# A change to a kernel

A Trainium2 kernel in raw Bass. Each change is traced through the code before it is run; then its result is given, and at the end why.

## The inputs

From the reference program:

~~~python
kernel_name = 'mk_conv_seq_d1_conv_nhwc768_r4_406329'
_drawn_inputs = setup_inputs
def setup_inputs(seed: int=0):
    np.random.seed(seed)
    _w = jnp.asarray
    def _rec_inputs():
        import jax
        import jax.numpy as jnp
        _gk = jax.random.key(seed)
        x = -0.0002221 + 1 * jax.random.normal(jax.random.fold_in(_gk, 1), (8, 16, 16, 192), jnp.float32)
        return x
    x = _rec_inputs()
    def _L0_conv_setup():
        import jax, jax.numpy as jnp
        import numpy as np
        B, H, W, C = (8, 16, 16, 192)
        HEADS = 12
        KD = C // HEADS
        WS = 14
        MLP_DIM = 768
        EPS = 1e-06
        def layer_norm(x, g, b):
            mu = jnp.mean(x, axis=-1, keepdims=True)
            var = jnp.var(x, axis=-1, keepdims=True)
            return (x - mu) * jax.lax.rsqrt(var + EPS) * g + b
        key = jax.random.key(seed)
        ks = jax.random.split(key, 10)
        s = 0.02
        return {'x': jax.random.normal(ks[0], (B, H, W, C), jnp.float32), 'ln1_g': jnp.ones((C,), jnp.float32), 'ln1_b': jnp.zeros((C,), jnp.float32), 'qkv_w': jax.random.normal(ks[1], (C, 3 * C), jnp.float32) * s, 'qkv_b': jnp.zeros((3 * C,), jnp.float32), 'proj_w': jax.random.normal(ks[2], (C, C), jnp.float32) * s, 'proj_b': jnp.zeros((C,), jnp.float32), 'rel_h': jax.random.normal(ks[3], (2 * WS - 1, KD), jnp.float32) * s, 'rel_w': jax.random.normal(ks[4], (2 * WS - 1, KD), jnp.float32) * s, 'ln2_g': jnp.ones((C,), jnp.float32), 'ln2_b': jnp.zeros((C,), jnp.float32), 'mlp_w1': jax.random.normal(ks[5], (C, MLP_DIM), jnp.float32) * s, 'mlp_b1': jnp.zeros((MLP_DIM,), jnp.float32), 'mlp_w2': jax.random.normal(ks[6], (MLP_DIM, C), jnp.float32) * s, 'mlp_b2': jnp.zeros((C,), jnp.float32)}
    _L0_conv_all = _L0_conv_setup()
    _L0_conv_in = {k: v for k, v in _L0_conv_all.items() if k in ('ln1_g', 'ln1_b', 'qkv_w', 'qkv_b', 'proj_w', 'proj_b', 'rel_h', 'rel_w', 'ln2_g', 'ln2_b', 'mlp_w1', 'mlp_b1', 'mlp_w2', 'mlp_b2')}
    del _L0_conv_all
    return {'x': x, 'L0_conv_ln1_g': _L0_conv_in['ln1_g'], 'L0_conv_ln1_b': _L0_conv_in['ln1_b'], 'L0_conv_qkv_w': _L0_conv_in['qkv_w'], 'L0_conv_qkv_b': _L0_conv_in['qkv_b'], 'L0_conv_proj_w': _L0_conv_in['proj_w'], 'L0_conv_proj_b': _L0_conv_in['proj_b'], 'L0_conv_rel_h': _L0_conv_in['rel_h'], 'L0_conv_rel_w': _L0_conv_in['rel_w'], 'L0_conv_ln2_g': _L0_conv_in['ln2_g'], 'L0_conv_ln2_b': _L0_conv_in['ln2_b'], 'L0_conv_mlp_w1': _L0_conv_in['mlp_w1'], 'L0_conv_mlp_b1': _L0_conv_in['mlp_b1'], 'L0_conv_mlp_w2': _L0_conv_in['mlp_w2'], 'L0_conv_mlp_b2': _L0_conv_in['mlp_b2']}
def setup_inputs(seed=0):
    import zlib
    import numpy as np
    out = dict(_drawn_inputs(seed))
    spreads = {'L0_conv_ln1_g': (1.0, 0.6),
     'L0_conv_ln1_b': (0.0, 0.8),
     'L0_conv_qkv_b': (0.0, 0.283),
     'L0_conv_proj_b': (0.0, 0.1),
     'L0_conv_ln2_g': (1.0, 0.6),
     'L0_conv_ln2_b': (0.0, 0.8),
     'L0_conv_mlp_b1': (0.0, 0.279),
     'L0_conv_mlp_b2': (0.0, 0.1)}
    factors = {'L0_conv_qkv_w': 6.735, 'L0_conv_rel_h': 8.0, 'L0_conv_rel_w': 8.0}
    for name, (base, spread) in spreads.items():
        noise = np.random.default_rng([zlib.crc32(name.encode()), seed]).standard_normal(out[name].shape)
        drawn = base * np.exp(spread * noise) if base else spread * noise
        out[name] = jnp.asarray(drawn.astype(out[name].dtype))
    for name, factor in factors.items():
        out[name] = (out[name] * factor).astype(out[name].dtype)
    return out
~~~

## The kernel

This version passes the check below. Parts that the changes do not touch are left out, as marked.

~~~python
from contextlib import ExitStack
import concourse.bass as bass
from concourse import mybir
F32 = mybir.dt.float32
F32R = mybir.dt.float32r
ACT = mybir.ActivationFunctionType
ALU = mybir.AluOpType
AX = mybir.AxisListType
B, H, W, C = 8, 16, 16, 192
HEADS = 12
KD = C // HEADS
WS = 14
MLP = 768
EPS = 1e-6
NIMG = H * W
T = B * NIMG
P = 128
NT = T // P
CHUNK = 512
NCH = T // CHUNK
WIN = WS * WS
HALF = WIN // 2
SIDE = WS * (W - WS)
REST = NIMG - WIN
MAIN = B * WIN
PAIR = 2 * REST
NP = B // 2
PADS = T
KCOLS = T + WIN
R_BIAS = 3 * KD
R_MASK = R_BIAS + 4 * WS
R_MAX = R_MASK + 6
ROWS = R_MAX + 2
MASKED = -1.0e30
A8 = 8
# ... lines 36 to 43 stand in the diff
    first = 4 * (group % 2) + group // 2
    return first, first + 2
def rest(ap):
    return ap[:, MAIN:T].rearrange("p (i t) -> p i t", i=B)
def window_attention_block(nc, x, qkv_w, proj_w, mlp_w1, mlp_w2, vectors, rows, rel, kconst, qconst, selector, ident_in, out):
    x_tiles = x.rearrange("b h w c -> (b h w) c").rearrange("(t p) c -> p t c", p=P)
    out_tiles = out.rearrange("b h w c -> (b h w) c").rearrange("(t p) c -> p t c", p=P)
    with ExitStack() as ctx:
# ... lines 52 to 56 left out
                n = 4
                for k in shape[1:]:
                    n *= k
                at += -(-n // 32) * 32
            assert at <= nc.sbuf_usable_end, (at, nc.sbuf_usable_end)
            return at, placed
# ... lines 63 to 73 stand in the diff
        split, (hl0, hl1, hl2, bias8, bias4) = room(
            end, ("hl0", [P, 2, T]), ("hl1", [P, 2, KCOLS]), ("hl2", [P, 2, KCOLS]), ("bias8", [P, 2, 2, T]),
            ("bias4", [P, 2, T]))
        hl = (hl0, hl1, hl2)
        hi, lo = [a[:, 0] for a in hl], [a[:, 1] for a in hl]
        bias = (bias8[:, 0], bias8[:, 1], bias4)
        late, (xres, xn2, h2h, h2l, h2s, full0, full1, gl, w10, w10h, w10l, w11, w11s, w11l, w2t, wp0, wp1, on0, rb, sel) = room(
            end, ("xres", [P, NT, C]), ("xn2", [P, NT, C]), ("h2h", [P, 2, CHUNK], F32R), ("h2l", [P, 2, CHUNK], F32R),
# ... lines 82 to 84 left out
            ("wp0", [P, C]), ("wp1", [C - P, C]), ("on0", [P, T]), ("rb", [P, 2, C]), ("sel", [A8, P]))
        assert late <= split
        gl_at = end + 2 * 4 * NT * C + 3 * 8 * CHUNK + 2 * 4 * CHUNK
        _, (xt, ht0, ht1, xf0, xf2, xf1, wq0, wq1, relc) = room(
            split, ("xt", [P, 2, 4, C]), ("ht0", [P, T]), ("ht1", [C - P, T]), ("xf0", [P, T]), ("xf2", [P, T]),
            ("xf1", [P, T]), ("wq0", [P, 3 * C]), ("wq1", [C - P, 3 * C]), ("relc", [P, 2, 2 * WS - 1]))
        _, (reld8, reld4) = room(split, ("reld8", [P, 2, 2 * WS - 1, A8]), ("reld4", [P, 2, 2 * WS - 1, HEADS - A8]))
        htw = (bias8[:, 0, 0], bias8[:, 1, 0])
        _, (qop2, kop2, pm, ppad, prest, osb, ot0, ot1) = room(
            split, ("qop2", [ROWS, T], F32R), ("kop2", [ROWS, KCOLS], F32R), ("pm", [HALF, 2, 2, 2 * WIN]),
            ("ppad", [HALF, 2, B * REST]), ("prest", [PAIR, B * REST]), ("osb", [P, 2, QUAD]),
            ("ot0", [P, T]), ("ot1", [C - P, T]))
        _, (on1,) = room(split, ("on1", [C - P, T]))
        rd = nc.alloc_sbuf_tensor_at("rd", [A8, 2, T], F32, offset=gl_at)
        qop, kop = (qop0, qop1, qop2), (kop0, kop1, kop2)
        xf = (xf0, xf1, xf2)
        s = {n: sem(n) for n in (
            "w_in", "rel_in", "rel_zero", "x0_in", "x1_in", "x2_in", "x3_in", "kst_in", "qst_in", "ops_const", "bs_ready", "v_ones",
            "var_ready", "std_ready", "rstd_ready", "xn_ready", "tp_done", "ht0_ready", "ht1_ready",
            "proj_done", "xf_ready", "hi_ready", "lo_ready", "bias_done", "bhi_ready", "blo_ready",
# ... lines 105 to 113 stand in the diff
        x_in = [s["x0_in"], s["x1_in"], s["x2_in"], s["x3_in"]]
        G1A, B1A, G1B, B1B, G2A, B2A, G2B, B2B = range(8)
        BQKV = 8
        BM1 = 11
        SCL = 17
        def place(h):
            if h < A8:
                return (0, KD * h), (1, KD * h)
            return (2, KD * (h - A8)), (2, 64 + KD * (h - A8))
        def bias_views(v):
            kind, b = v // 4, v % 4
            r0, r1 = (0, 112) if kind < 2 else (0, 56) if kind == 2 else (64, 120)
            bank = ps[r0:r1, 4 + v % 4, :].rearrange("p (j i t) -> p j i t", j=4, i=B)
            n = min(4, WS - 4 * b)
            def places(part):
                main = bias[min(kind, 2)][r0:r1, part]
                r = rest(main)
                main = main[:, 0:MAIN].rearrange("p (i h w) -> p i h w", i=B, h=WS)
                side = r[:, :, 0:SIDE].rearrange("p i (h w) -> p i h w", h=WS)
                low = r[:, :, SIDE:REST].rearrange("p i (h w) -> p i h w", w=W)
                if kind % 2 == 0:
                    main, side, low = (a.rearrange("p i h w -> p h i w") for a in (main, side, low))
                    return main[:, 4 * b:4 * b + n], side[:, 4 * b:4 * b + n], low
                main, side, low = (a.rearrange("p i h w -> p w i h") for a in (main, side, low))
                return main[:, 4 * b:4 * b + n], low[:, 4 * b:4 * b + 4], side
            if kind % 2 == 0:
                src = (bank[:, 0:n, :, 0:WS], bank[:, 0:n, :, WS:W], bank[:, 2:4])
# ... lines 141 to 152 stand in the diff
        block = ctx.enter_context(nc.Block())
        @block.sync
        def _(sp):
            def load_x(c):
                sp.dma_start(xt[:, c % 2], x_tiles[:, 4 * c:4 * c + 4, :]).then_inc(x_in[c], 16)
            load_x(0)
            sp.dma_start(ident[:], ident_in).then_inc(s["w_in"], 16)
            sp.dma_start(vec[:], vectors).then_inc(s["w_in"], 16)
            load_x(1)
            for wt, r0, r1 in ((wq0, 0, P), (wq1, P, C)):
                for d0, s0, n in ((0, 0, P), (P, C, P), (2 * P, P, C - P), (2 * P + C - P, C + P, 2 * C - P)):
                    sp.dma_start(wt[:, d0:d0 + n], qkv_w[r0:r1, s0:s0 + n]).then_inc(s["w_in"], 16)
            sp.dma_start(vbias[:], rows[0:1, :].to_broadcast([P, C])).then_inc(s["w_in"], 16)
            sp.dma_start(kst[R_BIAS:ROWS, :], kconst).then_inc(s["kst_in"], 16)
            sp.dma_start(kst[0:ROWS - R_MASK, :], qconst).then_inc(s["kst_in"], 16)
            for j in range(A8):
                sp.dma_start(relc[KD * j:KD * (j + 1)], rel).then_inc(s["rel_in"], 16)
            def lay_constants(slot):
                k, q = kop[slot].bitcast(F32), qop[slot].bitcast(F32)
                for dst, n, c0, w in ((0, B, 0, WIN), (MAIN, NP, WIN, PAIR), (PADS, 1, WIN + PAIR, WIN)):
                    sp.dma_start(k[R_BIAS:ROWS, dst:dst + n * w].rearrange("p (i t) -> p i t", i=n),
                                 kst[R_BIAS:ROWS, c0:c0 + w].unsqueeze(1).to_broadcast([ROWS - R_BIAS, n, w])
                                 ).then_inc(const_in[slot], 16)
                for dst, c0, w in ((0, 0, 2 * WIN), (MAIN, 2 * WIN, PAIR)):
                    sp.dma_start(q[R_MASK:ROWS, dst:dst + NP * w].rearrange("p (i t) -> p i t", i=NP),
                                 kst[0:ROWS - R_MASK, c0:c0 + w].unsqueeze(1).to_broadcast([ROWS - R_MASK, NP, w])
                                 ).then_inc(const_in[slot], 16)
            def load_operands(h):
                (tq, rq), (tk, rk) = place(h)
                q, k, sl = qop[h % RING].bitcast(F32), kop[h % RING].bitcast(F32), op_in[h % RING]
                if h >= RING:
                    sp.wait_ge(s["st_done"], 6 * (h - RING + 1))
                if h == 0:
                    sp.wait_ge(s["lo_ready"], 18)
                    sp.wait_ge(s["hi_ready"], 18)
                    sp.wait_ge(s["pads_ready"], 4)
                src = hl[tq][rq:rq + KD, :, 0:T]
                sp.dma_start(q[0:2 * KD], src).then_inc(sl, 16)
                sp.dma_start(q[2 * KD:R_BIAS], src[:, 0]).then_inc(sl, 16)
                src = hl[tk][rk:rk + KD]
                sp.dma_start(k[0:2 * KD], src[:, 0:1].to_broadcast([KD, 2, KCOLS])).then_inc(sl, 16)
                sp.dma_start(k[2 * KD:R_BIAS], src[:, 1]).then_inc(sl, 16)
                if h == 0:
                    sp.wait_ge(s["bhi_ready"], 8)
                    sp.wait_ge(s["blo_ready"], 8)
                if h == A8:
                    sp.wait_ge(s["bhi_ready"], 16)
                    sp.wait_ge(s["blo_ready"], 16)
                if h < A8:
                    sp.dma_start(q[R_BIAS:R_MASK], bias8[h:h + A8 * (WS - 1) + 1:A8]).then_inc(sl, 16)
                else:
                    n = HEADS - A8
                    for a_ in range(2):
                        r0 = 64 * a_ + h - A8
                        for l in range(2):
                            sp.dma_start(q[R_BIAS + 2 * a_ + l:R_MASK:4], bias4[r0:r0 + n * (WS - 1) + 1:n, l]).then_inc(sl, 16)
            sp.wait_ge(s["kst_in"], 32)
            lay_constants(0)
            for c in range(2, NCH):
                sp.wait_ge(s["tp_done"], 2 * (c - 1))
# ... lines 213 to 216 left out
            sp.wait_ge(s["bhi_ready"], 16)
            sp.wait_ge(s["blo_ready"], 16)
            lay_constants(2)
            for h in range(HEADS):
                if h + 2 < HEADS:
                    load_operands(h + 2)
                if h == HEADS - 3:
                    for n in range(HEADS - RING, HEADS):
                        sp.wait_ge(op_in[n % RING], operands_loaded(n))
                    for dst, src in ((w10[:], mlp_w1[0:P]), (w11[0:C - P], mlp_w1[P:C]), (w11[C - P:P], mlp_w1[P:C]),
                                     (sel[:], selector), (rb[:, 0], rows[1:2, :].to_broadcast([P, C])),
                                     (rb[:, 1], rows[2:3, :].to_broadcast([P, C])),
                                     (w2t[:], mlp_w2.rearrange("(m p) c -> p m c", p=P)),
                                     (wp0[:], proj_w[0:P]), (wp1[:], proj_w[P:C])):
                        sp.dma_start(dst, src).then_inc(s["late_in"], 16)
                    for t in range(0, NT, 4):
                        sp.dma_start(xres[:, t:t + 4], x_tiles[:, t:t + 4]).then_inc(s["late_in"], 16)
# ... lines 234 to 239 stand in the diff
                sp.wait_ge(s["y_ready"], t // 2 + 1)
                sp.dma_start(out_tiles[:, t:t + 2], xn2[:, t:t + 2]).then_inc(s["y_out"], 16)
            sp.wait_ge(s["y_out"], 16 * (NT // 2))
        @block.gpsimd
        def _(pool):
            g = nc.gpsimd
            n_chain = [0]
            def after(ins):
                n_chain[0] += 1
                ins.then_inc(s["chain_pool"], 1)
                pool.wait_ge(s["chain_pool"], n_chain[0])
            def normalise(c):
                pool.wait_ge(x_in[c], 16)
                pool.wait_ge(s["rstd_ready"], c + 1)
                for k in range(4):
                    t = 4 * c + k
                    g.tensor_scalar(xt[:, c % 2, k], xt[:, c % 2, k], rstd[:, t:t + 1], nmr[:, t:t + 1],
                                    ALU.mult, ALU.add).then_inc(s["xn_ready"], 1)
            def split_lo(m, c):
                pool.wait_ge(s["hi_ready"], 3 * c + m + 1)
                n = slice(2 * c * WIN, 2 * (c + 1) * WIN)
                g.tensor_tensor(lo[m][:, n].rearrange("p (i h w) -> p i h w", i=2, h=WS).bitcast(F32R),
                                natural(xf[m], 2 * c, 2)[:, :, 0:WS, 0:WS],
                                hi[m][:, n].rearrange("p (i h w) -> p i h w", i=2, h=WS),
                                ALU.subtract).then_inc(s["lo_ready"], 1)
# ... lines 265 to 272 left out
            pool.wait_ge(s["rel_in"], 16 * A8)
            pool.wait_ge(s["tp_done"], 2 * NCH)
            for d, nh in ((reld8, A8), (reld4, HEADS - A8)):
                g.tensor_tensor(d[:].rearrange("p a r j -> p (a r) j"),
                                relc[:].rearrange("p a r -> p (a r)").unsqueeze(2).to_broadcast([P, 2 * (2 * WS - 1), nh]),
                                vec[:, 24:24 + nh].unsqueeze(1).to_broadcast([P, 2 * (2 * WS - 1), nh]),
                                ALU.mult).then_inc(s["reld_ready"], 1)
            pool.wait_ge(s["bs_ready"], 1)
            def pads(m, n):
                b_ = bs[:, m:m + 1].to_broadcast([P, WIN])
                g.tensor_copy(hi[m][:, PADS:KCOLS].bitcast(F32R), b_).then_inc(s["pads_ready"], 1)
                pool.wait_ge(s["pads_ready"], 2 * n + 1)
                g.tensor_tensor(lo[m][:, PADS:KCOLS].bitcast(F32R), b_, hi[m][:, PADS:KCOLS],
                                ALU.subtract).then_inc(s["pads_ready"], 1)
            pads(1, 0)
# ... lines 288 to 299 stand in the diff
                g.tensor_tensor(xres[:, 4 * c:4 * c + 4], xres[:, 4 * c:4 * c + 4],
                                rb[:, 0:1].to_broadcast([P, 4, C]), ALU.add).then_inc(s["xpb_ready"], 1)
            for t in range(NT):
                if t % (NT // 2) == 0:
                    pool.wait_ge(s["st2_rstd"], t // (NT // 2) + 1)
                g.tensor_scalar(xn2[:, t], xres[:, t], rstd[:, t:t + 1], nmr[:, t:t + 1],
                                ALU.mult, ALU.add).then_inc(s["xn2_ready"], 1)
                if t % 4 == 3:
                    c = t // 4
                    pool.wait_ge(s["xn2_ready"], t + 1)
                    g.tensor_tensor(xres[:, 4 * c:4 * c + 4], xres[:, 4 * c:4 * c + 4],
                                    rb[:, 1:2].to_broadcast([P, 4, C]), ALU.add).then_inc(s["xb2_ready"], 1)
        @block.scalar
        def _(act):
            a = nc.scalar
            def std_of(c):
                act.wait_ge(s["var_ready"], c + 1)
                a.activation(std[:, 4 * c:4 * c + 4], var[:, 4 * c:4 * c + 4], ACT.Sqrt).then_inc(s["std_ready"], 1)
            def channels0(c):
                act.wait_ge(s["tp_done"], 2 * c + 1)
                a.activation(ht0[:, c * CHUNK:(c + 1) * CHUNK], ps[:, c % 2, :], ACT.Identity,
                             scale=vec[:, G1A:G1A + 1], bias=vec[:, B1A:B1A + 1]).then_inc(s["ht0_ready"], 1)
            def unit(m, c):
                u = 3 * c + m
                act.wait_ge(s["proj_done"], u + 1)
                a.activation(xf[m][:, c * CHUNK:(c + 1) * CHUNK], ps[:, 4 + u % 4, :], ACT.Identity,
                             scale=vec[:, SCL + m:SCL + m + 1], bias=bs[:, m:m + 1]).then_inc(s["xf_ready"], 1)
# ... lines 327 to 334 left out
                for m in range(3):
                    unit(m, c)
            act.wait_ge(s["v_done"], 10)
            for v in range(16):
                act.wait_ge(s["bias_done"], v + 1)
# ... lines 340 to 354 stand in the diff
                if h == 0 and gi == 0:
                    act.wait_ge(s["blo_ready"], 16)
                b0 = 2 + 2 * (n % 2)
                if gi < 4:
                    k = 4 * h + gi
                    if k >= 2:
                        act.wait_ge(s["pv_done"], 6 * ((k - 2) // 4) + (k - 2) % 4 + 1)
                    a.activation(pm[:, gi % 2], ps[0:HALF, b0:b0 + 2, 0:2 * WIN], ACT.Exp).then_inc(s["exp_done"], 1)
                elif gi == 4:
                    if h:
                        act.wait_ge(s["pv_done"], 6 * h)
                    a.activation(ppad[:], ps[0:HALF, b0:b0 + 2, 0:B * REST], ACT.Exp).then_inc(s["exp_done"], 1)
                else:
                    a.activation(prest[:], ps[0:PAIR, b0, 0:B * REST], ACT.Exp).then_inc(s["exp_done"], 1)
            def main_output(h):
                if h >= 2:
                    act.wait_ge(o_in[h % 2], 5 * 16 * (h // 2))
                act.wait_ge(s["pv_done"], 6 * h + 4)
                a.copy(osb[:, h % 2, 0:2 * WIN], ps[:, 6, 0:2 * WIN]).then_inc(s["osb_ready"], 1)
# ... lines 374 to 387 stand in the diff
                n = slice(NT // 2 * k, NT // 2 * (k + 1))
                act.wait_ge(s["st2_var"], k + 1)
                a.activation(std[:, n], var[:, n], ACT.Sqrt).then_inc(s["st2_std"], 1)
            def second_channels(c):
                if c >= 2:
                    act.wait_ge(s["m1_done"], 6 * (c - 1))
                act.wait_ge(s["tp2_done"], 2 * c + 1)
                a.activation(h2h[:, c % 2], ps[:, 6 + c % 2, :], ACT.Identity,
                             scale=vec[:, G2A:G2A + 1], bias=vec[:, B2A:B2A + 1]).then_inc(s["h2h_ready"], 1)
                act.wait_ge(s["tp2_done"], 2 * c + 2)
                a.activation(h2s[0:C - P, c % 2], ps[0:C - P, c % 2, :], ACT.Identity,
                             scale=vec[0:C - P, G2B:G2B + 1], bias=vec[0:C - P, B2B:B2B + 1]).then_inc(s["h2h_ready"], 1)
            second_channels(0)
            for c in range(NCH):
                for m in range(6):
                    n = 6 * c + m
                    act.wait_ge(s["m1_done"], n + 1)
                    if c >= 2 and m == 0:
                        act.wait_ge(s["m2_done"], 2 * (c - 1))
                    a.activation(gl[:, c % 2, m], ps[:, 2 + n % 2, :], ACT.Gelu,
                                 bias=vec[:, BM1 + m:BM1 + m + 1]).then_inc(s["gl_ready"], 1)
# ... lines 409 to 411 left out
        def _(dve):
            v_ = nc.vector
            n_chain = [0]
            def after(ins):
                n_chain[0] += 1
                ins.then_inc(s["chain_dve"], 1)
                dve.wait_ge(s["chain_dve"], n_chain[0])
# ... lines 419 to 433 left out
            v_.tensor_tensor(bs[:], vec[:, BQKV:BQKV + 3], vec[:, SCL:SCL + 3], ALU.mult).then_inc(s["bs_ready"], 1)
# ... lines 435 to 443 left out
            def channels1(c):
                dve.wait_ge(s["tp_done"], 2 * c + 2)
                v_.tensor_scalar(ht1[:, c * CHUNK:(c + 1) * CHUNK], ps[0:64, 2 + c % 2, :], vec[0:64, G1B:G1B + 1],
                                 vec[0:64, B1B:B1B + 1], ALU.mult, ALU.add).then_inc(s["ht1_ready"], 1)
# ... lines 448 to 455 left out
            def window_order(c):
                dve.wait_ge(s["ht0_ready"], c + 1)
                dve.wait_ge(s["ht1_ready"], c + 1)
                for kc, (ht, r) in enumerate(((ht0, P), (ht1, C - P))):
                    v_.tensor_copy(htw[kc][0:r, 2 * c * WIN:2 * (c + 1) * WIN].rearrange("p (i h w) -> p i h w", i=2, h=WS),
                                   natural(ht, 2 * c, 2)[:, :, 0:WS, 0:WS]).then_inc(s["htw_ready"], 1)
                if c == NCH - 1:
                    for kc, (ht, r) in enumerate(((ht0, P), (ht1, C - P))):
                        for o, i in rest_views(htw[kc][0:r], ht):
                            v_.tensor_copy(o, i).then_inc(s["htw_ready"], 1)
# ... lines 466 to 480 left out
            for m in range(3):
                for o, i in rest_views(hi[m], xf[m]):
                    v_.tensor_copy(o.bitcast(F32R), i).then_inc(s["hi_ready"], 1)
            dve.wait_ge(s["hi_ready"], 18)
            for m in range(3):
                for (o, i), (h_, _) in zip(rest_views(lo[m], xf[m]), rest_views(hi[m], xf[m])):
                    v_.tensor_tensor(o.bitcast(F32R), i, h_, ALU.subtract).then_inc(s["lo_ready"], 1)
            for u in range(10):
                dve.wait_ge(s["v_done"], u + 1)
                n = HALF if u < 8 else PAIR
                src = ps[0:n, u % 4, 0:2 * C].rearrange("p (k h d) -> p k h d", k=2, h=HEADS)
                dst = v_main[:, 2 * u:2 * u + 2] if u < 8 else v_rest[:, 2 * (u - 8):2 * (u - 8) + 2]
                for k in range(2):
                    o = v_.tensor_tensor(dst[:, k, :, 0:KD], src[:, k],
                                         vbias[0:n].rearrange("p (h d) -> p h d", h=HEADS), ALU.add)
                o.then_inc(s["v_ready"], 1)
            for v in range(16):
                dve.wait_ge(s["bhi_ready"], v + 1)
                for src, high, low in bias_views(v):
# ... lines 500 to 509 stand in the diff
                                     AX.X, ALU.max, negate=True).then_inc(s["max_ready"], 1)
                else:
# ... lines 512 to 532 stand in the diff
            dve.wait_ge(s["late_in"], N_LATE)
            v_.tensor_copy(w10h[:], w10[:])
            after(v_.tensor_copy(w11s[:], w11[:]))
            v_.tensor_tensor(w10l[:], w10[:], w10h[:], ALU.subtract).then_inc(s["w1_split"], 1)
            v_.tensor_tensor(w11l[:], w11[0:C - P], w11s[0:C - P], ALU.subtract).then_inc(s["w1_split"], 1)
            def tokens_of(ap, j):
                n = natural(ap, 2 * j, 2)
                return n[:, :, 0:WS, 0:WS], n[:, :, 0:WS, WS:W], n[:, :, WS:H, :]
            def in_quadrant(ap):
                r = ap[:, 2 * WIN:QUAD].rearrange("p (i t) -> p i t", i=2)
                return (ap[:, 0:2 * WIN].rearrange("p (i h w) -> p i h w", i=2, h=WS),
                        r[:, :, 0:SIDE].rearrange("p i (h w) -> p i h w", h=WS),
                        r[:, :, SIDE:REST].rearrange("p i (h w) -> p i h w", w=W))
            def normalise(k, j):
# ... lines 547 to 559 stand in the diff
                    dve.wait_ge(s["pr_done"], u + 1)
                    dve.wait_ge(s["xpb_ready"], c + 1)
                    v_.tensor_tensor(xres[:, 2 * u:2 * u + 2], ps[:, 2 + u % 4, 0:2 * C].rearrange("p (k c) -> p k c", k=2),
                                     xres[:, 2 * u:2 * u + 2], ALU.add).then_inc(s["x2_ready"], 1)
                for u in (2 * c, 2 * c + 1):
                    dve.wait_ge(s["x2_ready"], u + 1)
                    for t in (2 * u, 2 * u + 1):
                        o = v_.bn_stats(stats[:, t], xres[:, t])
                after(o)
                for t in range(4 * c, 4 * c + 4):
                    o = v_.bn_aggr(mv[:, t], stats[:, t])
                if c % 2:
                    after(o)
                    n = slice(4 * c - 4, 4 * c + 4)
                    v_.tensor_scalar(var[:, n], mv[:, n, 1], EPS, None, ALU.add).then_inc(s["st2_var"], 1)
# ... lines 575 to 587 left out
            def second_channels_lo(c):
                dve.wait_ge(s["h2h_ready"], 2 * c + 2)
# ... lines 590 to 592 left out
                if c >= 2:
                    dve.wait_ge(s["m1_done"], 6 * (c - 1))
                v_.tensor_tensor(h2l[:, c % 2], full0[:], h2h[:, c % 2], ALU.subtract).then_inc(s["h2l_ready"], 1)
                v_.tensor_tensor(h2s[C - P:P, c % 2], full1[:], h2s[0:C - P, c % 2], ALU.subtract).then_inc(s["h2l_ready"], 1)
            def results(c):
                for u in (2 * c, 2 * c + 1):
                    dve.wait_ge(s["m2_done"], u + 1)
                    dve.wait_ge(s["xb2_ready"], c + 1)
                    v_.tensor_tensor(xn2[:, 2 * u:2 * u + 2], ps[:, 4 + u % 2, 0:2 * C].rearrange("p (k c) -> p k c", k=2),
                                     xres[:, 2 * u:2 * u + 2], ALU.add).then_inc(s["y_ready"], 1)
# ... lines 603 to 608 left out
        def _(pe):
            mm = nc.tensor.matmul
# ... lines 611 to 640 left out
            for u in range(10):
# ... lines 642 to 644 left out
                if u == 0:
                    pe.wait_ge(s["htw_ready"], 2 * NCH + 4)
                if u >= 4:
                    pe.wait_ge(s["v_ready"], u - 3)
                for k in range(2):
                    n, c0 = (HALF, HALF * (2 * u + k)) if u < 8 else (PAIR, MAIN + PAIR * (2 * (u - 8) + k))
                    for kc, (wt, r) in enumerate(((wq0, P), (wq1, C - P))):
                        o = mm(ps[0:n, u % 4, C * k:C * (k + 1)], htw[kc][0:r, c0:c0 + n], wt[:, 2 * C:3 * C],
                               start=(kc == 0), stop=(kc == 1))
                o.then_inc(s["v_done"], 1)
            pe.wait_ge(s["reld_ready"], 2)
            pe.wait_ge(s["xf_ready"], 12)
            for v in range(16):
# ... lines 658 to 660 left out
                table, nh = (reld8, A8) if kind < 2 else (reld4, HEADS - A8)
                table = table[:, kind % 2].rearrange("p r j -> p (r j)")
                part = slice(0, 112) if kind < 2 else slice(0, 56) if kind == 2 else slice(64, 120)
                src = natural(xf0 if kind < 2 else xf2, 0, B)
                for j in range(4):
                    idx = 4 * b + j
                    shift0 = WS - 1 - idx % WS
                    r = src[:, :, idx, :] if kind in (0, 2) else src[:, :, :, idx]
                    o = mm(ps[part, 4 + v % 4, P * j:P * (j + 1)], table[:, shift0 * nh:(shift0 + WS) * nh], r,
# ... lines 670 to 686 stand in the diff
                    for t in range(2):
                        o = mm(ps[0:HALF, bank, WIN * t:WIN * (t + 1)],
                               q[0:R_MASK, WIN * n + HALF * t:WIN * n + HALF * (t + 1)],
                               kk[0:R_MASK, WIN * n:WIN * (n + 1)], start=True, stop=True)
                else:
                    c0 = MAIN + PAIR * (n - B)
                    mm(ps[0:PAIR, bank, 0:PAIR], q[0:R_MAX, c0:c0 + PAIR], kk[0:R_MAX, c0:c0 + PAIR], start=True, stop=True)
# ... lines 694 to 710 stand in the diff
                    pe.wait_ge(s["blo_ready"], 16)
                if gi < 4:
                    for i in range(2):
                        img = images_of(gi)[i]
                        for t in range(2):
                            o = mm(ps[0:HALF, b0 + i, WIN * t:WIN * (t + 1)],
                                   kk[:, WIN * img + HALF * t:WIN * img + HALF * (t + 1)],
                                   q[:, WIN * img:WIN * (img + 1)], start=True, stop=True)
                elif gi == 4:
                    for t in range(2):
                        o = mm(ps[0:HALF, b0 + t, 0:B * REST], kk[:, PADS + HALF * t:PADS + HALF * (t + 1)],
                               q[:, MAIN:T], start=True, stop=True)
                else:
                    for p_ in range(NP):
                        c0 = MAIN + PAIR * p_
                        o = mm(ps[0:PAIR, b0, PAIR * p_:PAIR * (p_ + 1)], kk[:, c0:c0 + PAIR], q[:, c0:c0 + PAIR],
                               start=True, stop=True)
                o.then_inc(s["st_done"], 1)
            def sums(h, gi):
                pe.wait_ge(s["exp_done"], 6 * h + gi + 1)
                if gi == 0 and h:
                    pe.wait_ge(s["osb_ready"], 2 * h - 1)
                if gi == 4 and h:
                    pe.wait_ge(s["osb_ready"], 2 * h)
                if gi < 4:
                    for t in range(2):
                        for i in range(2):
                            img = images_of(gi)[i]
                            r0, c0 = 32 * (img // 2), WIN * (img % 2)
                            o = mm(ps[r0:r0 + VD, 6, c0:c0 + WIN], v_main[:, 2 * img + t, h, :],
                                   pm[:, gi % 2, i, WIN * t:WIN * (t + 1)], start=(t == 0), stop=(t == 1))
                elif gi == 4:
                    for t in range(2):
                        for p_ in range(NP):
                            o = mm(ps[32 * p_:32 * p_ + VD, 7, 0:PAIR], v_pad[:, h, :],
                                   ppad[:, t, PAIR * p_:PAIR * (p_ + 1)], start=(t == 0), stop=False)
                else:
                    for p_ in range(NP):
                        o = mm(ps[32 * p_:32 * p_ + VD, 7, 0:PAIR], v_rest[:, p_, h, :],
                               prest[:, PAIR * p_:PAIR * (p_ + 1)], start=False, stop=True)
                o.then_inc(s["pv_done"], 1)
            def spread(k, j):
                n, heads = ((P, A8), (C - P, HEADS - A8))[k]
# ... lines 754 to 772 stand in the diff
                for gi in range(6):
                    g = 12 * h + 2 * gi + LEAD
                    weights(h, gi)
                    scores_for_maxima(g)
                    if gi:
                        sums(h, gi - 1)
                    elif h:
                        sums(h - 1, 5)
                    scores_for_maxima(g + 1)
                    if h == HEADS - 1 and gi in (1, 2, 3, 4):
                        spread(0, gi - 1)
            sums(HEADS - 1, 5)
            def projection(c):
                for u in (2 * c, 2 * c + 1):
                    if u == 0:
                        pe.wait_ge(s["exp_done"], 6 * HEADS)
# ... lines 789 to 791 left out
                    for k in range(2):
                        t = 2 * u + k
                        for kc, (o_, w_) in enumerate(((on0, wp0), (on1, wp1))):
                            o = mm(ps[:, 2 + u % 4, C * k:C * (k + 1)], o_[:, P * t:P * (t + 1)], w_[:],
# ... lines 796 to 807 left out
            def second_transposes(c):
                if c == 0:
                    pe.wait_ge(s["osb_ready"], 2 * HEADS)
                    pe.wait_ge(s["on_ready"], 8)
                transposes(c, late_src, s["xn2_ready"], s["tp2_done"], (6, 0), (s["h2h_ready"], s["h2l_ready"]), 2)
            def hidden(c):
                pe.wait_ge(s["h2h_ready"], 2 * (c + 1))
                pe.wait_ge(s["h2l_ready"], 2 * (c + 1))
                for m in range(6):
                    n = 6 * c + m
                    if n == 0:
                        pe.wait_ge(s["w1_split"], 2)
                        pe.wait_ge(s["x2_ready"], NT // 2)
                    if n >= 2:
                        pe.wait_ge(s["gl_ready"], n - 1)
# ... lines 823 to 826 left out
                    o.then_inc(s["m1_done"], 1)
                    if m == 2 and c + 1 < NCH:
                        second_transposes(c + 1)
            def second_layer(c):
                pe.wait_ge(s["gl_ready"], 6 * (c + 1))
                for u in (2 * c, 2 * c + 1):
                    if u >= 2:
                        pe.wait_ge(s["y_ready"], u - 1)
# ... lines 835 to 839 left out
                    o.then_inc(s["m2_done"], 1)
# ... lines 841 to 870 left out
    for n, (_, _, cls) in enumerate(cols[WIN:WIN + PAIR]):
# ... lines 872 to 913 left out
~~~

## The check

Each version is built for the chip and then run in the instruction-level simulator with its race detector on. The run must end, and the outputs must be finite and agree with the reference within bounds. A version can fail by a data race, a semaphore race, a deadlock, NaN or inf, wrong values, a read of memory that it has not written, or a refusal by the build. The simulator fills memory that was never written with NaN and refuses most reads of bytes that still belong to an earlier tile.

## Change 1, to the kernel above

~~~diff
--- before.py
+++ after.py
@@ -36,8 +36,7 @@
 VD = KD + 1
 QUAD = 2 * WIN + PAIR
 RING = 3
-LEAD = 6
-NMAX = 2 * (2 * B + NP)
+LEAD = 5
 def natural(ap, img0, n):
     return ap[:, img0 * NIMG:(img0 + n) * NIMG].rearrange("p (i h w) -> p i h w", i=n, h=H)
 def images_of(group):
@@ -63,11 +62,12 @@
         def sem(name):
             return ctx.enter_context(nc.semaphore(name))
         ps = ctx.enter_context(nc.psum_tensor("ps", [P, 8, 512], F32))
-        end, (ident, vec, vbias, bs, stats, mv, var, std, rstd, nmr, nmax, parts, shift, den,
+        end, (ident, vec, vbias, bs, stats, mv, var, std, rstd, nmr, nmax, parts, parts_rest, shift, shift_rest, den,
               v_main, v_rest, v_pad, kst, qop0, qop1, kop0, kop1) = room(
             base, ("ident", [P, P]), ("vec", [P, 32]), ("vbias", [P, C]), ("bs", [P, 3]), ("stats", [P, NT, 6]),
             ("mv", [P, NT, 2]), ("var", [P, NT]), ("std", [P, NT]), ("rstd", [P, NT]), ("nmr", [P, NT]),
-            ("nmax", [PAIR, 2, NMAX // 2]), ("parts", [PAIR, 2, NMAX]), ("shift", [NMAX, 2, PAIR]), ("den", [P, QUAD // 2]),
+            ("nmax", [PAIR, 2, 2 * B + NP]), ("parts", [HALF, 2, 4 * B]), ("parts_rest", [PAIR, 2, 2 * NP]),
+            ("shift", [4 * B, 2, HALF]), ("shift_rest", [2 * NP, 2, PAIR]), ("den", [P, QUAD // 2]),
             ("v_main", [HALF, 2 * B, HEADS, VD]), ("v_rest", [PAIR, NP, HEADS, VD]),
             ("v_pad", [HALF, HEADS, VD]), ("kst", [ROWS, 512]), ("qop0", [ROWS, T], F32R), ("qop1", [ROWS, T], F32R),
             ("kop0", [ROWS, KCOLS], F32R), ("kop1", [ROWS, KCOLS], F32R))
@@ -105,9 +105,10 @@
             "v_done", "v_ready", "op_in", "op_in1", "op_in2", "s_done", "max_ready", "mt_done", "shift_ready", "shift_in", "shift_in1",
             "st_done", "exp_done", "pv_done", "osb_ready", "o_in", "o_in1", "psum_zero",
             "late_in", "rden_ready", "bc_done", "on_ready", "pr_done", "x2_ready", "st2_var", "st2_std", "st2_rstd", "xn2_ready",
-            "tp2_done", "h2h_ready", "h2l_ready", "w1_split", "m1_done", "gl_ready", "m2_done", "y_ready", "y_out", "chain_dve", "chain_pool", "xpb_ready", "parts_ready", "rd0_in", "rd1_in", "xb2_ready", "pads_ready", "c0_in", "c1_in", "c2_in", "reld_ready", "htw_ready",
+            "tp2_done", "h2h_ready", "h2l_ready", "w1_split", "m1_done", "gl_ready", "m2_done", "y_ready", "y_out", "chain_dve", "chain_pool", "xpb_ready", "parts_ready", "rest_shift_in", "rest_shift_in1", "last_out_in", "rd0_in", "rd1_in", "xb2_ready", "pads_ready", "c0_in", "c1_in", "c2_in", "reld_ready", "htw_ready",
         )}
         op_in = [s["op_in"], s["op_in1"], s["op_in2"]]
+        rest_shift_in = [s["rest_shift_in"], s["rest_shift_in1"]]
         shift_in = [s["shift_in"], s["shift_in1"]]
         o_in = [s["o_in"], s["o_in1"]]
         const_in = [s["c0_in"], s["c1_in"], s["c2_in"]]
@@ -141,12 +142,15 @@
             else:
                 src = (bank[:, 0:n, :, 0:WS], bank[:, :, :, WS:H], bank[:, 2:4, :, 0:WS])
             return list(zip(src, places(0), places(1)))[:3 if b == 3 else 2]
-        def score_bank(h, n):
-            return (13 * h + n - (1 if 0 < h and n < 2 else 0)) % 2
-        def max_bank(h):
-            return (13 * h + (14 if h + 1 < HEADS else 12)) % 2
-        def spread_bank(k, j):
-            return (max_bank(HEADS - 1) + 1 + j) % 2
+        def score_bank(n):
+            return (n + (n > 1) + (n > 9)) % 2
+        REST_MAX_BANK, MAIN_MAX_BANK = 0, 1
+        def spread_bank(j):
+            return (1 + j) % 2
+        def output_rows(h):
+            dst, r0 = (ot0, KD * h) if h < A8 else (ot1, KD * (h - A8))
+            return [(den[8 * h:8 * (h + 1)], osb[KD:P:32, h % 2])] + [
+                (dst[r0:r0 + KD, QUAD * j:QUAD * (j + 1)], osb[32 * j:32 * j + KD, h % 2]) for j in range(4)]
         def operands_loaded(h):
             return 16 * sum(5 if n < A8 else 8 for n in range(h % RING, h + 1, RING))
         N_LATE = 13 * 16
@@ -234,6 +238,9 @@
                 if h == HEADS - 1:
                     sp.wait_ge(s["rden_ready"], 1)
                     sp.dma_start(rd[:, 0], den[0:8 * A8]).then_inc(s["rd0_in"], 16)
+            sp.wait_ge(s["osb_ready"], 2 * HEADS)
+            for dst, src in output_rows(HEADS - 1):
+                sp.dma_start(dst, src).then_inc(s["last_out_in"], 16)
             sp.wait_ge(s["rden_ready"], 2)
             sp.dma_start(rd[0:HEADS - A8, 1], den[8 * A8:8 * HEADS]).then_inc(s["rd1_in"], 16)
             for t in range(0, NT, 2):
@@ -288,12 +295,9 @@
             pads(2, 1)
             def store_heads_output(h):
                 pool.wait_ge(s["osb_ready"], 2 * (h + 1))
-                pool.dma_start(den[8 * h:8 * (h + 1)], osb[KD:P:32, h % 2]).then_inc(o_in[h % 2], 16)
-                dst, r0 = (ot0, KD * h) if h < A8 else (ot1, KD * (h - A8))
-                for j in range(4):
-                    pool.dma_start(dst[r0:r0 + KD, QUAD * j:QUAD * (j + 1)],
-                                 osb[32 * j:32 * j + KD, h % 2]).then_inc(o_in[h % 2], 16)
-            for h in range(HEADS):
+                for dst, src in output_rows(h):
+                    pool.dma_start(dst, src).then_inc(o_in[h % 2], 16)
+            for h in range(HEADS - 1):
                 store_heads_output(h)
             pool.wait_ge(s["late_in"], N_LATE)
             for c in range(NCH):
@@ -340,15 +344,22 @@
                 for src, high, _ in bias_views(v):
                     o = a.copy(high.bitcast(F32R), src)
                 o.then_inc(s["bhi_ready"], 1)
-            def shifts(h):
-                act.wait_ge(s["mt_done"], h + 1)
+            def main_shifts(h):
+                act.wait_ge(s["mt_done"], 2 * h + 1)
                 if h >= 2:
-                    act.wait_ge(shift_in[h % 2], 32 * (h // 2))
-                a.copy(shift[:, h % 2].bitcast(F32R), ps[0:NMAX, max_bank(h), 0:PAIR]).then_inc(s["shift_ready"], 1)
-                act.wait_ge(s["shift_ready"], h + 1)
-                q = qop[h % RING].bitcast(F32)[R_MAX:ROWS]
-                act.dma_start(q[:, 0:MAIN], shift[0:4 * B, h % 2, 0:HALF]).then_inc(shift_in[h % 2], 16)
-                act.dma_start(q[:, MAIN:T], shift[4 * B:NMAX, h % 2]).then_inc(shift_in[h % 2], 16)
+                    act.wait_ge(shift_in[h % 2], 16 * (h // 2))
+                a.copy(shift[:, h % 2].bitcast(F32R), ps[0:4 * B, MAIN_MAX_BANK, 0:HALF]).then_inc(s["shift_ready"], 1)
+                act.wait_ge(s["shift_ready"], 2 * h + 1)
+                q = qop[h % RING].bitcast(F32)
+                act.dma_start(q[R_MAX:ROWS, 0:MAIN], shift[:, h % 2]).then_inc(shift_in[h % 2], 16)
+            def rest_shifts(h):
+                act.wait_ge(s["mt_done"], 2 * h + 2)
+                if h >= 2:
+                    act.wait_ge(rest_shift_in[h % 2], 16 * (h // 2))
+                a.copy(shift_rest[:, h % 2].bitcast(F32R), ps[0:2 * NP, REST_MAX_BANK, 0:PAIR]).then_inc(s["shift_ready"], 1)
+                act.wait_ge(s["shift_ready"], 2 * h + 2)
+                q = qop[h % RING].bitcast(F32)
+                act.dma_start(q[R_MAX:ROWS, MAIN:T], shift_rest[:, h % 2]).then_inc(rest_shift_in[h % 2], 16)
             def exp_group(h, gi):
                 n = 6 * h + gi
                 act.wait_ge(s["st_done"], n + 1)
@@ -374,14 +385,17 @@
             def rest_output(h):
                 act.wait_ge(s["pv_done"], 6 * h + 6)
                 a.copy(osb[:, h % 2, 2 * WIN:QUAD], ps[:, 7, 0:PAIR]).then_inc(s["osb_ready"], 1)
-            shifts(0)
+            main_shifts(0)
+            rest_shifts(0)
             for h in range(HEADS):
                 for gi in range(6):
                     exp_group(h, gi)
                     if gi == 0 and h:
                         rest_output(h - 1)
+                    if gi == (9 - LEAD) // 2 and h + 1 < HEADS:
+                        main_shifts(h + 1)
                     if gi == (13 - LEAD) // 2 and h + 1 < HEADS:
-                        shifts(h + 1)
+                        rest_shifts(h + 1)
                 main_output(h)
             rest_output(HEADS - 1)
             for k in range(2):
@@ -500,10 +514,10 @@
                     o = v_.tensor_tensor(low.bitcast(F32R), src, high, ALU.subtract)
                 o.then_inc(s["blo_ready"], 1)
             def maxima(h, n):
-                k, bank = 12 * h + n, score_bank(h, n)
+                k, bank = 12 * h + n, score_bank(n)
                 dve.wait_ge(s["s_done"], k + 1)
                 if n == 0 and h >= 2:
-                    dve.wait_ge(s["mt_done"], h - 1)
+                    dve.wait_ge(s["mt_done"], 2 * (h - 1))
                 if n < B:
                     v_.tensor_reduce(nmax[0:HALF, h % 2, 2 * n:2 * n + 2],
                                      ps[0:HALF, bank, 0:2 * WIN].rearrange("p (t k) -> p t k", t=2),
@@ -512,21 +526,19 @@
                     p_ = 2 * B + n - B
                     v_.tensor_reduce(nmax[:, h % 2, p_:p_ + 1], ps[0:PAIR, bank, 0:PAIR + WIN],
                                      AX.X, ALU.max, negate=True).then_inc(s["max_ready"], 1)
-            def maxima_parts(h):
-                dve.wait_ge(s["max_ready"], 12 * (h + 1))
-                n, p_ = nmax[:, h % 2], parts[:, h % 2]
-                views = ((n[:, 0:2 * B], p_[:, 0:2 * B], p_[:, 2 * B:4 * B]),
-                         (n[:, 2 * B:2 * B + NP], p_[:, 4 * B:4 * B + NP], p_[:, 4 * B + NP:NMAX]))
-                for m, high, _ in views:
-                    o = v_.tensor_copy(high.bitcast(F32R), m)
-                after(o)
-                for m, high, low in views:
-                    o = v_.tensor_tensor(low.bitcast(F32R), m, high, ALU.subtract)
-                o.then_inc(s["parts_ready"], 1)
+            def maxima_parts(high, low, m, n_done):
+                dve.wait_ge(s["max_ready"], n_done)
+                after(v_.tensor_copy(high.bitcast(F32R), m))
+                v_.tensor_tensor(low.bitcast(F32R), m, high, ALU.subtract).then_inc(s["parts_ready"], 1)
             for h in range(HEADS):
-                for n in range(12):
+                for n in range(B):
                     maxima(h, n)
-                maxima_parts(h)
+                p_ = parts[:, h % 2]
+                maxima_parts(p_[:, 0:2 * B], p_[:, 2 * B:4 * B], nmax[0:HALF, h % 2, 0:2 * B], 12 * h + B)
+                for n in range(B, 12):
+                    maxima(h, n)
+                p_ = parts_rest[:, h % 2]
+                maxima_parts(p_[:, 0:NP], p_[:, NP:2 * NP], nmax[:, h % 2, 2 * B:2 * B + NP], 12 * (h + 1))
             dve.wait_ge(o_in[0], 5 * 16 * A8 // 2)
             dve.wait_ge(o_in[1], 5 * 16 * A8 // 2)
             v_.reciprocal(den[0:8 * A8], den[0:8 * A8]).then_inc(s["rden_ready"], 1)
@@ -547,13 +559,14 @@
                 dst, src, n = ((on0, ot0, P), (on1, ot1, C - P))[k]
                 dve.wait_ge(s["bc_done"], 4 * k + j + 1)
                 for d, x1, x2 in zip(tokens_of(dst[0:n], j), in_quadrant(src[0:n, QUAD * j:QUAD * (j + 1)]),
-                                     in_quadrant(ps[0:n, spread_bank(k, j), :])):
+                                     in_quadrant(ps[0:n, spread_bank(j), :])):
                     o = v_.tensor_tensor(d, x1, x2, ALU.mult)
                 o.then_inc(s["on_ready"], 1)
             for j in range(4):
                 normalise(0, j)
             dve.wait_ge(o_in[0], 5 * 16 * HEADS // 2)
-            dve.wait_ge(o_in[1], 5 * 16 * HEADS // 2)
+            dve.wait_ge(o_in[1], 5 * 16 * (HEADS // 2 - 1))
+            dve.wait_ge(s["last_out_in"], 5 * 16)
             v_.reciprocal(den[8 * A8:8 * HEADS], den[8 * A8:8 * HEADS]).then_inc(s["rden_ready"], 1)
             def residual(c):
                 for u in (2 * c, 2 * c + 1):
@@ -670,17 +683,19 @@
                            start=True, stop=True)
                 o.then_inc(s["bias_done"], 1)
             def score_piece(h, n):
-                k, bank = 12 * h + n, score_bank(h, n)
+                k, bank = 12 * h + n, score_bank(n)
                 q, kk = qop[h % RING], kop[h % RING]
                 if n == 0:
                     pe.wait_ge(op_in[h % RING], operands_loaded(h))
                     pe.wait_ge(const_in[h % RING], 5 * 16)
                     if h == 0:
                         pe.wait_ge(s["v_ready"], 10)
-                if h and n == 2:
+                if n == 10 or h and n == 2:
                     pe.wait_ge(s["max_ready"], k)
+                elif n == 11:
+                    pe.wait_ge(s["shift_ready"], 2 * h + 1)
                 elif h and n == 3:
-                    pe.wait_ge(s["shift_ready"], h)
+                    pe.wait_ge(s["shift_ready"], 2 * h)
                 elif k >= 2:
                     pe.wait_ge(s["max_ready"], k - 1)
                 if n < B:
@@ -694,17 +709,24 @@
                     o = mm(ps[0:PAIR, bank, PAIR:PAIR + WIN], q[0:R_MAX, c0:c0 + PAIR], kk[0:R_MAX, PADS:KCOLS],
                            start=True, stop=True)
                 o.then_inc(s["s_done"], 1)
-            def max_rows(h):
-                pe.wait_ge(s["parts_ready"], h + 1)
+            def main_max_rows(h):
+                pe.wait_ge(s["max_ready"], 12 * h + 9)
+                pe.wait_ge(s["parts_ready"], 2 * h + 1)
+                nc.tensor.transpose(ps[0:4 * B, MAIN_MAX_BANK, 0:HALF], parts[:, h % 2, :],
+                                    ident[0:HALF, 0:HALF]).then_inc(s["mt_done"], 1)
+            def rest_max_rows(h):
+                pe.wait_ge(s["parts_ready"], 2 * h + 2)
                 if h + 1 < HEADS:
                     pe.wait_ge(s["max_ready"], 12 * (h + 1) + 1)
-                nc.tensor.transpose(ps[0:NMAX, max_bank(h), 0:PAIR], parts[:, h % 2, :],
+                nc.tensor.transpose(ps[0:2 * NP, REST_MAX_BANK, 0:PAIR], parts_rest[:, h % 2, :],
                                     ident[0:PAIR, 0:PAIR]).then_inc(s["mt_done"], 1)
             def weights(h, gi):
                 n = 6 * h + gi
                 q, kk, b0 = qop[h % RING], kop[h % RING], 2 + 2 * (n % 2)
                 if gi == 0:
-                    pe.wait_ge(shift_in[h % 2], 32 * (h // 2 + 1))
+                    pe.wait_ge(shift_in[h % 2], 16 * (h // 2 + 1))
+                if gi == 4:
+                    pe.wait_ge(rest_shift_in[h % 2], 16 * (h // 2 + 1))
                 if n >= 2:
                     pe.wait_ge(s["exp_done"], n - 1)
                 if h == 0 and gi < 2:
@@ -754,19 +776,23 @@
                 if j == 0:
                     pe.wait_ge((s["rd0_in"], s["rd1_in"])[k], 16)
                     pe.wait_ge(s["late_in"], N_LATE)
-                    pe.wait_ge(s["shift_ready"], HEADS)
+                    pe.wait_ge(s["shift_ready"], 2 * HEADS)
                 if 4 * k + j >= 2:
                     pe.wait_ge(s["on_ready"], 4 * k + j - 1)
-                mm(ps[0:n, spread_bank(k, j), :], sel[0:heads, 0:n], rd[0:heads, k, QUAD * j:QUAD * (j + 1)],
+                mm(ps[0:n, spread_bank(j), :], sel[0:heads, 0:n], rd[0:heads, k, QUAD * j:QUAD * (j + 1)],
                    start=True, stop=True).then_inc(s["bc_done"], 1)
             def scores_for_maxima(g):
                 h, n = g // 12 + 1, g % 12
                 if h < HEADS:
                     score_piece(h, n)
+                if n == 9 and h < HEADS:
+                    main_max_rows(h)
                 if n == 1 and h <= HEADS:
-                    max_rows(h - 1)
+                    rest_max_rows(h - 1)
             for n in range(12):
                 score_piece(0, n)
+                if n == 9:
+                    main_max_rows(0)
             for g in range(LEAD):
                 scores_for_maxima(g)
             for h in range(HEADS):
~~~

### Trace

1. Diff by hunk.
 - Constants: `LEAD` goes from 6 to 5 and `NMAX` is dropped.
 - Allocation: `parts` and `shift` each split into a main and a rest buffer, and `nmax` is [120, 2, 20].
 - Semaphores: `rest_shift_in`, `rest_shift_in1` and `last_out_in` are added.
 - Banks: `score_bank(n)` no longer depends on h; `REST_MAX_BANK` is 0 and `MAIN_MAX_BANK` is 1; `spread_bank(j)` and `output_rows` are new.
 - Sync queue: the last head's five output DMAs move here, and the gpsimd loop stops at `HEADS - 1`.
 - Scalar: `shifts` becomes `main_shifts` and `rest_shifts`.
 - Vector: `maxima_parts` runs twice per head and `mt_done` counts two per head.
 - Tensor: `score_piece` waits, `main_max_rows`, `rest_max_rows`, weight waits, and `spread` waits all change.

2. Shapes. B=8, NP=4, HALF=98, PAIR=120, MAIN=1568. `shift[:, h % 2]` is 32x98 = 3136 elements, and `q[R_MAX:ROWS, 0:MAIN]` is 2x1568 = 3136. `shift_rest` is 8x120 = 960, against 2x480 = 960. High rows come first in both, so row order matches. `nmax` holds 16 main plus 4 rest columns, 20 in all. The main copy reads only `nmax[0:HALF, ...]`, which `maxima` for n<8 writes; the rest copy reads 120 rows, all written for n>=8. The sizes agree, and no unwritten row is read.

3. Space. Per partition the new buffers add roughly 0.8 KiB after padding (`shift` 784 padded to 800, `shift_rest` 960, `parts` 256, `parts_rest` 64, against 960 and 320 before). The total cannot be formed from the printed lines.

4. Bank table for `(n + (n > 1) + (n > 9)) % 2`: n=0 gives 0, n=1 gives 1, n=2 gives 3%2=1, n=3 gives 0, n=4 gives 1, n=5 gives 0, n=6 gives 1, n=7 gives 0, n=8 gives 1, n=9 gives 0, n=10 gives 12%2=0, n=11 gives 1. Pieces 1 and 2 share bank 1, and pieces 9 and 10 share bank 0. Those two pairs need a wait for the piece immediately before.

5. Pair 9/10. `if n == 10 or h and n == 2: pe.wait_ge(s["max_ready"], k)` gives `max_ready >= 12h+10`, so the maxima of n=9 have finished. It holds for every h, since `n == 10` stands alone in the `or`.

6. Pair 1/2, middle head h=5: k=62, the wait is `max_ready >= 62`, so pieces up to k=61, meaning n=1, have been reduced. Ordered.

7. Pair 1/2, first head h=0. Does the same wait apply? `h and n == 2` is false because h is 0. `n == 11` is false, and `h and n == 3` is false. The remaining branch is `elif k >= 2: pe.wait_ge(s["max_ready"], k - 1)`, with k=2: `max_ready >= 1`. One increment means only `maxima(0, 0)` has finished. Piece (0,2) then writes `ps[0:HALF, 1, 0:392]`. `maxima(0, 1)` reads `ps[0:HALF, 1, 0:2 * WIN]`, the same bytes of bank 1, and it starts on `s_done >= 2`, which piece (0,1) raises. Its completion is `max_ready = 2`, which the tensor queue does not await before piece (0,2).

8. Does another line close step 7? `score_piece` is printed whole, and its other waits (`op_in`, `const_in`, `v_ready`) stand under `n == 0`. The caller is `for n in range(12): score_piece(0, n)`, with `main_max_rows(0)` only after n=9, so nothing lies between pieces 1 and 2. Vector-queue order does not help, since the writer is another engine. The replaced formula gave n % 2 for h=0, which put piece 2 in bank 0; the new formula skips a bank slot for head 0 as well, where no rest transpose sits between n=1 and n=2. The read and the write are therefore unordered. The Trainium skill's page on PSUM says that a tensor-engine write and a vector-engine read of one bank and quadrant at once raise a collision error, with nothing arbitrating.

9. Remaining banks. Main transpose in bank 1: `max_ready >= 12h+9` covers n=8, the last bank 1 reader. Piece 11 in bank 1 waits `shift_ready >= 2h+1`, the main copy of h. Next head: piece 0 waits for n=10, and piece 1 waits for n=11. Rest transpose in bank 0 waits for n=0 of head h+1, and piece 3 waits `shift_ready >= 2(h+1)`, the rest copy. All of these are closed.

10. Could the new shift waits deadlock? Start-up: piece (0,11) waits `shift_ready >= 1`; `main_shifts(0)` needs `mt_done >= 1`, issued after piece 9. Piece (1,3) waits 2; `rest_shifts(0)` needs the transpose after (1,1). Steady state with LEAD=5: (h+1,9) is issued in gi=2 after `weights(h, 2)`, and the scalar queue runs `main_shifts(h+1)` after `exp_group(h, 2)`; (h+1,11) comes in gi=3. (h+2,1) comes in gi=4 and `rest_shifts` follows `exp_group(h, 4)`; (h+2,3) comes in gi=5. No cycle appears.

11. Reuse of `parts`: `maxima(h, 0)` for h>=2 waits `mt_done >= 2*(h-1)`, both transposes of h-2 and earlier, since the tensor queue issues main h, rest h, main h+1. `shift` is guarded by `16 * (h // 2)` on its own semaphore, and likewise `shift_rest`. The early main shift DMA writes rows from R_MAX up, while pieces 10 and 11 read rows 0:R_MAX; these are disjoint.

12. Outputs. `o_in[0]` gets heads 0 to 10 even, 6x80 = 480; `o_in[1]` gets 5x80 = 400, and the vector queue waits 400 plus `last_out_in >= 80`. The sync queue waits `osb_ready >= 24` before reading `osb`. The counts agree.

13. Weighing. Everything except step 7 closes. The missing ordering in step 7 exists on every schedule, at the third score piece of head 0, ahead of any numeric comparison. A wrong maximum might also follow, but the race is met first. The forecast is a data race on PSUM bank 1 between `score_piece(0, 2)` and `maxima(0, 1)`.

Verdict before the run: it fails with a data race (chance of passing: 4 in 100).

### Result

The version failed with a data race.

~~~text
PsumBankConflict: PSUM bank conflict (core 0): PE WRITE(ps) and the earlier DVE READ(ps) both use PSUM bank 1, partitions 0-31, and nothing orders them: the earlier instruction is DVE instruction #148 and engine PE is only synchronized with DVE instructions through #147.
Prior Instruction I-1224 : DVE TensorReduce wait:S[s_done]>=2 out=[dt.float32@nmax_59_set+2:[[40, 98], [1, 2]]] in=[dt.float32@ps_set+512:[[4096, 98], [196, 2], [1, 196]]] op=AluOpType.max axis=AxisListType.X negate=True  update:S[max_ready]++1
Current Instruction I-2014 :  PE Matmult wait:S[max_ready]>=1 out=[dt.float32@ps_set+512:[[4096, 98], [1, 196]]] in=[dt.float32r@kop0_71_set+392:[[2244, 104], [1, 196]], dt.float32r@qop0_69_set+392:[[2048, 104], [1, 98]]] start_tensor_calc=True stop_tensor_calc=True tile_size=(128, 128) tile_position=(0, 0) 
~~~

## Trying a fix

Step 7 found this fault. The message's PE write after `S[max_ready]>=1` is `score_piece(0, 2)`; the DVE read after `S[s_done]>=2`, in bank 1, is `maxima(0, 1)`. Piece 2 must wait for `max_ready >= k` at head 0 too.

~~~diff
--- before.py
+++ after.py
@@ -691,5 +691,5 @@
                     if h == 0:
                         pe.wait_ge(s["v_ready"], 10)
-                if n == 10 or h and n == 2:
+                if n in (2, 10):
                     pe.wait_ge(s["max_ready"], k)
                 elif n == 11:
~~~

Head 0's piece 2 now waits for `max_ready >= 2`, raised by `maxima(0, 1)`, whose input piece is already issued, so no cycle arises. Later heads keep their waits, and the other printed reuses of banks 0 and 1 stay ordered. No count or space changes. The race stopped the run early, so a later fault in the split shifts, the moved output DMAs or left-out code could still show; a pass is likely. Chance of passing: 86 in 100.

The patched version passed the check.

The run confirms that the wait cures the race at head 0 and that no later fault stops the simulator; the patched version was not run on a chip. The patch adds no more order than needed. It gives up the overlap of `score_piece(0, 2)` with `maxima(0, 1)`, which sharing bank 1 rules out; all of the change's hunks stay.

## Why change 1 failed

The rule that decides the case comes from the code and the message: two neighbouring pieces on one bank need a wait for the reduce of the piece immediately before, at head 0 as at the others. Before the change, head 0 alternated banks, so a wait for the piece two back was enough. A chip is exposed too: the overlap can raise a collision error, and a write landing first would also spoil the maxima.

The trace in hindsight. The forecast was right. Step 7 decided it, and step 8 ruled out the other waits and saw that the old formula put piece 2 of head 0 in bank 0. Recounted, the deciding steps 4, 5 and 7 hold, as do 62 for h=5, 3136 and 960 elements, and 480 and 400 for the outputs. The patched version, differing only in that wait, bears out steps 9 to 12 in the simulator: bank reuse, the start-up of the shift waits, reuse of `parts`, and the output counts. Step 3's space total stayed open, since left-out lines enter it; the build succeeded.

To carry over. When a change remaps which PSUM bank each loop trip uses, tabulate the banks and check, for each trip, that its waits cover the last reader of its bank. Evaluate the wait branch for the first outer iteration too, where a guard such as `h and n == 2` is false.
